# A change to a kernel

A Trainium2 kernel in raw Bass. Each change is traced through the code before it is run; then its result is given, and at the end why.

## The kernel

This version passes the check below. Parts that the changes do not touch are left out, as marked.

~~~python
from contextlib import ExitStack
import concourse.bass as bass
from concourse import mybir
F32 = mybir.dt.float32
BF16 = mybir.dt.bfloat16
F16 = mybir.dt.float16
U8 = mybir.dt.uint8
ALU = mybir.AluOpType
ACT = mybir.ActivationFunctionType
AX = mybir.AxisListType
B = 128
N = 128
D = 256
# ... lines 14 to 19 left out
SCALE = DH**-0.5
# ... lines 21 to 26 left out
def wait(eng, sem, count):
    if not isinstance(count, int) or count > 0:
        eng.wait_ge(sem, count)
class Chain:
    def __init__(self, eng, sem, per=0, missing=0):
        self.eng, self.sem, self.per, self.missing, self.n, self.at = eng, sem, per, missing, 0, 0
# ... lines 33 to 35 left out
    def mark(self, ins):
        ins.then_inc(self.sem, 1)
        self.n += 1
        return self.at + self.n
    def settle(self, count):
        self.eng.wait_ge(self.sem, count)
    def link(self, ins):
        self.settle(self.mark(ins))
# ... lines 44 to 52 left out
def program(nc, x, adj, adj_t, nodemask, w_qkv, w_out, b_out, w1_t, wv, bv, aw, ab, wk, bk, w3, a3, out):
    with ExitStack() as top:
        x_res = top.enter_context(nc.sbuf_tensor("x_res", [N, B, D], F32))
        ident = top.enter_context(nc.sbuf_tensor("ident", [128, 128], F32))
# ... lines 57 to 63 left out
def tools(nc, tag):
    ctx = ExitStack()
    def sb(name, shape, dt=F32):
        return ctx.enter_context(nc.sbuf_tensor(f"{tag}_{name}", shape, dt))
    def bank(name):
        return ctx.enter_context(nc.psum_tensor(f"{tag}_ps_{name}", [128, BANK], F32))
    return ctx, sb, bank
def layer0(nc, x_res, ident, consts, x, adj, nodemask, w_qkv, w_out, b_out):
# ... lines 72 to 74 left out
    ctx, sb, bank = tools(nc, "a")
    with ctx:
# ... lines 77 to 86 left out
        x_in = [sb(f"x_in{p}", [N, 2, D]) for p in range(2)]
        xb = [sb(f"xb{p}", [N, 2, D]) for p in range(2)]
        adj_in = [sb(f"adj_in{p}", [N, 2, N]) for p in range(2)]
# ... lines 90 to 121 left out
        sem = lambda name: ctx.enter_context(nc.semaphore(f"a_{name}"))
        w_loaded, zeroed, sel_made, mask_made, mask_turned, tables = map(sem, "w_loaded zeroed sel_made mask_made mask_turned tables".split())
        x_loaded = [sem(f"x_loaded{p}") for p in range(2)]
        adj_loaded = [sem(f"adj_loaded{p}") for p in range(2)]
        proj_done, projA, projD = map(sem, "proj_done projA projD".split())
        scores, max_done, exp_done, attn, turned, turned_sb = map(sem, "scores max_done exp_done attn turned turned_sb".split())
        ctx_done, ctx_lo, ctx_hi, out_done, res_done = map(sem, "ctx_done ctx_lo ctx_hi out_done res_done".split())
        e_done, gate_done, xb_done, var_done, rstd_done, ln_done = map(sem, "e_done gate_done xb_done var_done rstd_done ln_done".split())
        dve_chain = sem("dve_chain")
        w_most, w_spread, x_most_done, x_spread, scale_done = map(sem, "w_most w_spread x_most_done x_spread scale_done".split())
        X, QA, KA, QB, KB, V0, V1 = range(7)
# ... lines 133 to 138 left out
        def there(t, r):
            return not isinstance(t, int) or 2 * t + r < GROUPS
        def copied(eng, m, chunk):
            who, k = COPY[chunk]
            wait(eng, projA if who == "A" else projD, PER[who] * m + k)
        block = nc.Block()
        with block:
            @block.sync
            def _(sp):
                cols = w_qkv.rearrange("(k p) (h i d) -> p k i h d", p=128, i=3, d=DH)
                for k in range(KT):
                    for i in range(3):
                        sp.dma_start(w_raw[:, k, i * INNER:(i + 1) * INNER].rearrange("p (h d) -> p h d", d=DH), cols[:, k, i]).then_inc(w_loaded, 16)
                sp.dma_start(wout_sb[:], w_out.rearrange("(c p) n -> p c n", p=128)).then_inc(w_loaded, 16)
                sp.dma_start(b_bc[:], b_out.unsqueeze(0).to_broadcast([128, D])).then_inc(w_loaded, 16)
                sp.dma_start(mask_u8[:], nodemask).then_inc(w_loaded, 16)
                def load(t):
                    for p in range(2):
                        m = 2 * t + p
                        wait(sp, xb_done, m - 1)
                        wait(sp, proj_done, 7 * (m - 2) + 1)
                        sp.dma_start(x_in[p][:], x[bass.ds(2 * m, 2)].rearrange("g n d -> n g d")).then_inc(x_loaded[p], 16)
                        wait(sp, gate_done, m - 1)
                        sp.dma_start(adj_in[p][:], adj[bass.ds(2 * m, 2)].rearrange("g i j -> i g j")).then_inc(adj_loaded[p], 16)
                        sp.dma_start(mrow_in[p][:], nodemask[bass.ds(2 * m, 2)].unsqueeze(0).to_broadcast([N, 2, N])).then_inc(adj_loaded[p], 16)
                steps(sp, GROUPS // 2, load)
            @block.gpsimd
            def _(pool):
# ... lines 167 to 173 left out
                def add_bias(t, r):
                    m, p, k = group(t, r)
                    pool.wait_ge(x_loaded[p], 16 * (k + 1))
                    if isinstance(m, int) and m == 0:
                        pool.wait_ge(w_loaded, WEIGHTS)
                    wait(pool, res_done, 2 * m - 2)
                    nc.gpsimd.tensor_tensor(xb[p][:], x_in[p][:], b_bc[:].unsqueeze(1).to_broadcast([N, 2, D]), ALU.add).then_inc(xb_done, 1)
                def prepare(t, r):
                    m, p, k = group(t, r)
                    pool.wait_ge(adj_loaded[p], 32 * (k + 1))
                    pool.wait_ge(e_done, m + 1)
                    wait(pool, attn, 4 * (m - 1))
# ... lines 186 to 195 left out
                def rstd_of(g, p):
                    wait(pool, var_done, g + 1)
                    nc.gpsimd.tensor_tensor(rstd[p][:], veps[p][:], minus_half[:], ALU.pow).then_inc(rstd_done, 1)
                def spread(t, r):
# ... lines 200 to 202 left out
                    nc.gpsimd.partition_all_reduce(x_max[:], x_least[:], 128, bass.bass_isa.ReduceOp.max).then_inc(x_spread, 1)
# ... lines 204 to 224 left out
            def _(act):
# ... lines 226 to 244 left out
                def exp_adj(t, r):
                    m, p, k = group(t, r)
                    act.wait_ge(adj_loaded[p], 32 * (k + 1))
                    wait(act, gate_done, m)
                    nc.scalar.copy(mrow[:], mrow_in[p][:])
                    nc.scalar.activation(e_adj[:], adj_in[p][:], ACT.Exp, scale=-1.0).then_inc(e_done, 1)
                def exp_scores(u, p):
                    act.wait_ge(max_done, u + 1)
                    for h in range(UH):
                        last = nc.scalar.activation(prob[p][:, h, :], ps_score[p][:, h * N:(h + 1) * N], ACT.Exp,
                                                    bias=negmax[p][:, h:h + 1], scale=SCALE, accum_out=rowsum[p][:, h:h + 1])
# ... lines 256 to 262 left out
                def body(t):
                    for r in range(2):
                        for u in range(4):
# ... lines 266 to 268 left out
                            act.wait_ge(turned, unit + 1)
# ... lines 270 to 281 left out
            def _(dve):
                setup = Chain(dve, mask_made)
# ... lines 284 to 292 left out
                nc.vector.tensor_scalar(row_uniform[:], ps_out[0][:, 0:B], -LAMBDA / N, LAMBDA / N, ALU.mult, ALU.add).then_inc(tables, 1)
# ... lines 294 to 298 left out
                def magnitude(t, r):
                    m, p, k = group(t, r)
                    dve.wait_ge(x_loaded[p], 16 * (k + 1))
                    nc.vector.tensor_reduce(x_most[:], x_in[p][:], op=ALU.max, axis=AX.XY, apply_absolute_value=True).then_inc(x_most_done, 1)
                def scale_of(t, r):
# ... lines 304 to 307 left out
                    nc.vector.tensor_scalar(back[p][:], x_scale[:], w.scale[:], None, ALU.mult).then_inc(scale_done, 1)
                def copy_x_lo(t, r):
# ... lines 310 to 312 left out
                    nc.vector.scalar_tensor_tensor(out=xT_lo[:].rearrange(flat), in0=ps_proj[(r + X) % 2][:], scalar=x_inv[:],
                                                   in1=xT_hi[:].rearrange(flat), op0=ALU.mult, op1=ALU.subtract).then_inc(projD, 1)
                def copy_ka(t, r):
# ... lines 316 to 319 left out
                    nc.vector.tensor_scalar(kT[p][64:128, 0:2, :, 1, :], src[64:128], back[p][64:128, :], None, ALU.mult).then_inc(projD, 1)
# ... lines 321 to 323 left out
                def negated(u, p, found):
                    chain.settle(found)
                    nc.vector.tensor_scalar(negmax[p][:], top4[:], -SCALE, None, ALU.mult).then_inc(max_done, 1)
# ... lines 327 to 332 left out
                def weigh(p, gp, gg, found):
                    chain.settle(found)
                    for h in range(UH):
                        last = nc.vector.scalar_tensor_tensor(out=prob[p][:, h, :], in0=prob[p][:, h, :], scalar=rinv[:, h:h + 1],
                                                              in1=gate[gp][:, gg, :], op0=ALU.mult, op1=ALU.add)
                    last.then_inc(attn, 1)
                def residual(g, p, gg):
                    dve.wait_ge(out_done, g + 1)
                    nc.vector.tensor_tensor(y[gg][:], ps_out[gg][:, 0:D], xb[p][:, gg, :], ALU.add).then_inc(res_done, 1)
# ... lines 342 to 345 left out
                    nc.vector.tensor_scalar(veps[gg][:], mv[gg][:, 1:2], LN_EPS, None, ALU.add).then_inc(var_done, 1)
                def norm(g, gg):
                    dve.wait_ge(rstd_done, g + 1)
                    nc.vector.tensor_scalar(x_res[:, bass.ds(g, 1), :].rearrange("p a d -> p (a d)"), y[gg][:], mv[gg][:, 0:1], rstd[gg][:],
                                            ALU.subtract, ALU.mult).then_inc(ln_done, 1)
# ... lines 351 to 417 left out
            def _(pe):
# ... lines 419 to 421 left out
                def chunk(t, r, c):
                    m, p, k = group(t, r)
                    dst = ps_proj[(r + c) % 2]
                    if c < 2:
                        who, kth = COPY[c + 5]
                        wait(pe, projA if who == "A" else projD, PER[who] * (m - 1) + kth)
                    else:
                        copied(pe, m, c - 2)
                    if c == X:
                        pe.wait_ge(x_loaded[p], 16 * (k + 1))
                        for kt in range(KT):
                            for g in range(2):
                                last = nc.tensor.transpose(dst[:, (2 * kt + g) * N:(2 * kt + g + 1) * N],
                                                           x_in[p][:, g, kt * 128:(kt + 1) * 128], ident[:])
# ... lines 436 to 438 left out
                    else:
                        if c == QA:
                            copied(pe, m, X)
# ... lines 442 to 448 left out
                def score(t, r, u):
# ... lines 450 to 454 left out
                    wait(pe, exp_done, 4 * m + u - 1)
                    dst = ps_score[u % 2]
                    nc.tensor.matmul(dst[:], sel_bf[:, bass.ds(g, 1)].to_broadcast([B, 128]),
# ... lines 458 to 463 left out
                def turn(unit, u):
                    pe.wait_ge(attn, unit + 1)
                    wait(pe, turned_sb, unit)
                    for h in range(UH):
                        last = nc.tensor.transpose(ps_probT[:, h * N:(h + 1) * N], prob[u % 2][:, h, :], ident[:])
                    last.then_inc(turned, 1)
# ... lines 470 to 473 left out
                chunk(0, 1, X)
                chunk(0, 1, QA)
                turn(0, 0)
                def body(t):
                    for r in range(2):
                        n = 2 * t + r
                        for u in range(4):
# ... lines 481 to 491 left out
                            wait(pe, ctx_lo, unit)
                            wait(pe, ctx_hi, unit)
# ... lines 494 to 506 left out
                            if u % 2 == 0:
                                wait(pe, res_done, 2 * n + gg - 1)
# ... lines 509 to 515 left out
class Norm:
    def __init__(self, nc, sb, sem, consts):
# ... lines 518 to 524 left out
        self.shift = [sb(f"shift{p}", [N, 1]) for p in range(4)]
        self.y_done, self.var_done, self.rstd_done, self.ln_done = map(sem, "y_done var_done rstd_done ln_done".split())
# ... lines 527 to 532 left out
    def variance(self, chain, r, found):
        chain.settle(found)
        self.nc.vector.tensor_scalar(self.veps[r][:], self.mv[r][:, 1:2], LN_EPS, None, ALU.add).then_inc(self.var_done, 1)
    def root(self, pool, g, r):
# ... lines 537 to 539 left out
        self.nc.gpsimd.tensor_tensor(self.shift[r][:], self.mv[r][:, 0:1], self.rstd[r][:], ALU.mult)
        pool.drain()
        self.nc.gpsimd.tensor_tensor(self.shift[r][:], self.shift[r][:], self.minus_one[:], ALU.mult).then_inc(self.rstd_done, 1)
    def result(self, act, dst, g, r):
        act.wait_ge(self.rstd_done, g + 1)
        self.nc.scalar.activation(dst, self.y[r][:], ACT.Identity, bias=self.shift[r][:], scale=self.rstd[r][:]).then_inc(self.ln_done, 1)
class Split:
    def __init__(self, sb, tag, columns, groups, raw=None):
# ... lines 548 to 553 left out
        self.scale = sb(f"{tag}_scale", [128, n])
        self.inverse = sb(f"{tag}_inverse", [128, n])
    def magnitudes(self, nc):
        for i, (a, b) in enumerate(self.groups):
            last = nc.vector.tensor_reduce(self.most[:, i:i + 1], self.raw[:, :, a:b], op=ALU.max, axis=AX.XY, apply_absolute_value=True)
        return last
    def spread(self, nc):
        return nc.gpsimd.partition_all_reduce(self.scale[:], self.most[:], 128, bass.bass_isa.ReduceOp.max)
    def divide(self, nc, link):
        link(nc.vector.tensor_scalar(self.scale[:], self.scale[:], HEADROOM, TINY, ALU.mult, ALU.max))
        link(nc.vector.reciprocal(self.inverse[:], self.scale[:]))
        for i, (a, b) in enumerate(self.groups):
            link(nc.vector.tensor_scalar(self.hi[:, :, a:b], self.raw[:, :, a:b], self.inverse[:, i:i + 1], None, ALU.mult))
            link(nc.vector.scalar_tensor_tensor(out=self.lo[:, :, a:b], in0=self.raw[:, :, a:b], scalar=self.inverse[:, i:i + 1],
                                                in1=self.hi[:, :, a:b], op0=ALU.mult, op1=ALU.subtract))
def split_product(nc, dst, left, right):
    passes = [(kt, a, b) for kt in range(KT) for a, b in ((0, 0), (0, 1), (1, 0))]
    for i, (kt, a, b) in enumerate(passes):
        last = nc.tensor.matmul(dst, left[a][kt], right[b][kt], start=i == 0, stop=i == len(passes) - 1)
    return last
def graph_of(x_res, g):
    return x_res[:, bass.ds(g, 1), :].rearrange("p a d -> p (a d)")
class Feed:
    def __init__(self, nc, sb, sem, bank, ident, x_res, adj_t):
        self.nc, self.ident, self.x_res, self.adj_t = nc, ident, x_res, adj_t
        self.x_in = [sb(f"x_in{p}", [N, 2, D]) for p in range(2)]
        self.adj_in = [sb(f"adj_in{p}", [N, 2, N]) for p in range(2)]
        self.hi = [sb(f"xT_hi{p}", [128, KT, 2 * N], F16) for p in range(2)]
        self.lo = [sb(f"xT_lo{p}", [128, KT, 2 * N], F16) for p in range(2)]
        self.ps = bank("x")
# ... lines 584 to 599 stand in the diff
        pe.wait_ge(self.x_loaded[p], 16 * (k + 1))
        wait(pe, self.lo_done, m)
        for kt in range(KT):
            for g in range(2):
                last = self.nc.tensor.transpose(self.ps[:, (2 * kt + g) * N:(2 * kt + g + 1) * N],
                                                self.x_in[p][:, g, kt * 128:(kt + 1) * 128], self.ident[:])
        last.then_inc(self.turned, 1)
    def copy_hi(self, act, t, q):
        act.wait_ge(self.turned, 2 * t + q + 1)
        self.nc.scalar.copy(self.hi[q % 2][:].rearrange("p k n -> p (k n)"), self.ps[:]).then_inc(self.hi_done, 1)
    def copy_lo(self, dve, t, q):
        dve.wait_ge(self.hi_done, 2 * t + q + 1)
        flat = "p k n -> p (k n)"
        self.nc.vector.tensor_tensor(self.lo[q % 2][:].rearrange(flat), self.ps[:], self.hi[q % 2][:].rearrange(flat),
                                     ALU.subtract).then_inc(self.lo_done, 1)
    def graph(self, q, p):
        return [[w[q][:, kt, p * N:(p + 1) * N] for kt in range(KT)] for w in (self.hi, self.lo)]
def there(g):
    return not isinstance(g, int) or 0 <= g < B
def layer1(nc, x_res, ident, consts, adj_t, w1_t):
    DEG_EPS = 1e-6
    ctx, sb, bank = tools(nc, "b")
    with ctx:
        sem = lambda name: ctx.enter_context(nc.semaphore(f"b_{name}"))
# ... lines 624 to 630 left out
        w_loaded, w_most, w_spread, set_up, w_ready, proj_done, proj_sb, agg_done, z_done, dve_chain = map(
            sem, "w_loaded w_most w_spread set_up w_ready proj_done proj_sb agg_done z_done dve_chain".split())
        feed = Feed(nc, sb, sem, bank, ident, x_res, adj_t)
        ln = Norm(nc, sb, sem, consts)
        with nc.Block() as block:
            @block.sync
            def _(sp):
                halves = w1_t.rearrange("(h k p) o -> p k h o", h=2, p=128)
                for h in range(2):
                    sp.dma_start(w.raw[:, :, (1 - h) * D:(2 - h) * D], halves[:, :, h, :]).then_inc(w_loaded, 16)
                feed.load(sp, agg_done, 2)
            @block.gpsimd
            def _(pool):
                pool.wait_ge(w_most, 1)
                w.spread(nc).then_inc(w_spread, 1)
                def body(t):
                    for r in range(4):
                        g = 4 * t + r
                        if there(g - 1):
                            ln.root(pool, g - 1, (r - 1) % 4)
                steps(pool, B // 4, body)
                ln.root(pool, B - 1, 3)
            @block.scalar
            def _(act):
                feed.copy_hi(act, 0, 0)
                def body(t):
                    for r in range(4):
                        g = 4 * t + r
                        if r % 2 == 0 and there(g + 2):
                            feed.copy_hi(act, t, r // 2 + 1)
# ... lines 661 to 663 left out
                        wait(act, z_done, g - 1)
                        nc.scalar.mul(xw[r % 2][:, :, 0:D], ps_proj[r % 2][:].rearrange("p (h d) -> p h d", h=2), w.scale[:]).then_inc(proj_sb, 1)
                        if there(g - 3):
                            ln.result(act, graph_of(x_res, g - 3), g - 3, (r - 3) % 4)
                steps(act, B // 4, body)
                for r in range(1, 4):
                    ln.result(act, x_res[:, B - 4 + r, :], B - 4 + r, r)
                act.wait_ge(ln.ln_done, B)
            @block.vector
            def _(dve):
                dve.wait_ge(w_loaded, 32)
                w.magnitudes(nc).then_inc(w_most, 1)
                setup = Chain(dve, set_up)
                for p in range(2):
                    setup.link(nc.vector.memset(xw[p][:, :, D:D + 1], 1.0))
                dve.wait_ge(w_spread, 1)
                w.divide(nc, setup.link)
                nc.vector.memset(deg[:], 0.0).then_inc(w_ready, 1)
                feed.copy_lo(dve, 0, 0)
                feed.copy_lo(dve, 0, 1)
                chain = Chain(dve, dve_chain, per=4 * (2 + ln.MARKS), missing=ln.MARKS)
                def body(t):
                    chain.begin(t)
                    for r in range(4):
                        g, p, last = 4 * t + r, r % 2, (r - 1) % 4
                        stats = there(g - 1)
                        if p == 1 and there(g + 3):
                            feed.copy_lo(dve, t, r // 2 + 2)
                        dve.wait_ge(agg_done, g + 1)
                        floor = chain.mark(nc.vector.tensor_scalar(deg[:], ps_agg[p][:, D:D + 1], DEG_EPS, None, ALU.max))
                        if stats:
                            halves = ln.halves(dve, chain, g - 1, last)
# ... lines 696 to 700 left out
                        nc.vector.scalar_tensor_tensor(out=z[:], in0=ps_agg[p][:, 0:D], scalar=rdeg[:], in1=xw[p][:, 1, 0:D],
                                                       op0=ALU.mult, op1=ALU.add).then_inc(z_done, 1)
                        if stats:
                            whole = ln.whole(chain, last)
                        wait(dve, ln.ln_done, g - 3)
                        dve.wait_ge(z_done, g + 1)
                        nc.vector.scalar_tensor_tensor(out=ln.y[r][:], in0=z[:], scalar=0.0, in1=graph_of(x_res, g),
                                                       op0=ALU.max, op1=ALU.add).then_inc(ln.y_done, 1)
                        if stats:
                            ln.variance(chain, last, whole)
# ... lines 711 to 714 left out
                chain.settle(ln.halves(dve, chain, B - 1, 3))
                nc.vector.memset(deg[:], 0.0)
                ln.variance(chain, 3, ln.whole(chain, 3))
            @block.tensor
            def _(pe):
                def aggregate(t, r):
                    g, p, q = 4 * t + r, r % 2, r // 2 % 2
                    pe.wait_ge(proj_sb, g + 1)
                    wait(pe, z_done, g - 1)
                    if p == 0:
                        pe.wait_ge(feed.adj_loaded[q], 16 * (t + 1))
                    nc.tensor.matmul(ps_agg[p][:, 0:D + 1], feed.adj_in[q][:, p, :], xw[p][:, 0, :], start=True, stop=True).then_inc(agg_done, 1)
                feed.transpose(pe, 0, 0)
                pe.wait_ge(w_ready, 1)
                def body(t):
                    for r in range(4):
                        g, p, q = 4 * t + r, r % 2, r // 2
                        if p == 0:
                            pe.wait_ge(feed.lo_done, 2 * t + q + 1)
                            if there(g + 2):
                                feed.transpose(pe, t, q + 1)
                        wait(pe, proj_sb, g - 1)
                        split_product(nc, ps_proj[p][:], feed.graph(q, p), [[v[:, kt, :] for kt in range(KT)] for v in (w.hi, w.lo)]).then_inc(proj_done, 1)
                        if there(g - 1):
                            aggregate(t if r else t - 1, (r - 1) % 4)
                steps(pe, B // 4, body)
                aggregate(B // 4 - 1, 3)
def layer2(nc, x_res, ident, consts, adj_t, wv, bv, aw, ab, wk, bk):
    K = 3
    SLOPE = 0.2
    SUM_EPS = 1e-12
    ctx, sb, bank = tools(nc, "c")
    with ctx:
        sem = lambda name: ctx.enter_context(nc.semaphore(f"c_{name}"))
        S0 = K * D
        wa = Split(sb, "wa", D + 2, [(0, D), (D, D + 2)])
        wb = Split(sb, "wb", 2 * D, [(0, 2 * D)])
        wv_sb = sb("wv", [128, KT, D])
        aw_bc = sb("aw_bc", [128, 2, D])
        bv_bc = sb("bv_bc", [128, D])
# ... lines 755 to 779 stand in the diff
        WEIGHTS = 8 * 16
        with nc.Block() as block:
            @block.sync
            def _(sp):
                wk_v = wk.rearrange("c (k p) o -> c p k o", p=128)
                sp.dma_start(wa.raw[:, :, 0:D], wk_v[2]).then_inc(w_loaded, 16)
                sp.dma_start(wb.raw[:, :, 0:D], wk_v[0]).then_inc(w_loaded, 16)
                sp.dma_start(wb.raw[:, :, D:2 * D], wk_v[1]).then_inc(w_loaded, 16)
                sp.dma_start(wv_sb[:], wv.rearrange("(k p) o -> p k o", p=128)).then_inc(w_loaded, 16)
                sp.dma_start(aw_bc[:], aw.rearrange("(c o) a -> a c o", c=2).to_broadcast([128, 2, D])).then_inc(w_loaded, 16)
                sp.dma_start(bv_bc[:], bv.unsqueeze(0).to_broadcast([128, D])).then_inc(w_loaded, 16)
                sp.dma_start(bk_bc[:], bk.unsqueeze(0).to_broadcast([128, K, D])).then_inc(w_loaded, 16)
                sp.dma_start(ab_bc[:], ab.unsqueeze(0).to_broadcast([128, 1])).then_inc(w_loaded, 16)
                feed.load(sp, alpha_done, 2)
            @block.gpsimd
            def _(pool):
                pool.wait_ge(w_most, 1)
                wa.spread(nc)
                wb.spread(nc).then_inc(w_spread, 1)
                pool.wait_ge(w_ready, 1)
                def body(t):
                    for r in range(4):
# ... lines 802 to 810 stand in the diff
            def _(act):
                feed.copy_hi(act, 0, 0)
                act.wait_ge(w_ready, 1)
                def body(t):
                    for r in range(4):
# ... lines 816 to 822 stand in the diff
                        wait(act, h_done, g - 3)
# ... lines 824 to 832 stand in the diff
                act.wait_ge(ln.ln_done, B)
            @block.vector
            def _(dve):
                dve.wait_ge(w_loaded, WEIGHTS)
                setup = Chain(dve, set_up)
                for c in range(2):
                    for k in range(KT):
                        setup.link(nc.vector.tensor_tensor(prod[:], wv_sb[:, k, :], aw_bc[:, c, :], ALU.mult))
                        setup.link(nc.vector.reduce_sum(wa.raw[:, k, D + c:D + c + 1], prod[:], AX.X))
                wa.magnitudes(nc)
# ... lines 843 to 857 stand in the diff
                chain = Chain(dve, dve_chain, per=4 * (2 + ln.MARKS), missing=2 * 2 + 4 * ln.MARKS)
                def body(t):
                    chain.begin(t)
                    for r in range(4):
                        slot(t, r)
                    if not (isinstance(t, int) and t > 0):
# ... lines 864 to 915 stand in the diff
                        feed.copy_lo(dve, t, r // 2 + 1)
                steps(dve, B // 4, body, lead=2)
                chain.begin(B // 4)
                for r in range(4):
                    slot(B // 4, r, new=False)
            @block.tensor
            def _(pe):
                feed.transpose(pe, 0, 0)
                pe.wait_ge(w_ready, 1)
                def product1(g, r):
                    pe.wait_ge(alpha_done, g + 1)
                    pe.wait_ge(y2_sb, g + 1)
                    wait(pe, z_done, g)
                    nc.tensor.matmul(ps_ay[:, 0:D + 1], alpha[r][:], y2[r % 2][:], start=True, stop=True).then_inc(ay_done, 1)
                def product2(g, r):
                    pe.wait_ge(z_done, g + 1)
                    wait(pe, h_done, g)
                    nc.tensor.matmul(ps_az[:, 0:D], alpha[r][:], z[r % 2][:], start=True, stop=True).then_inc(az_done, 1)
                def body(t):
                    for r in range(4):
                        g, p, q = 4 * t + r, r % 2, r // 2
                        if p == 0:
                            pe.wait_ge(feed.lo_done, 2 * t + q + 1)
                            if there(g + 2):
                                feed.transpose(pe, t, q + 1)
                        wait(pe, y2_sb, g - 1)
                        split_product(nc, ps_a[p][:, 0:D + 2], feed.graph(q, p), [[v[:, kt, :] for kt in range(KT)] for v in (wa.hi, wa.lo)]).then_inc(a_done, 1)
# ... lines 943 to 949 stand in the diff
                        if there(g - 2):
                            product2(g - 2, (r - 2) % 4)
                steps(pe, B // 4, body)
                product1(B - 1, 3)
                product2(B - 2, 2)
                product2(B - 1, 3)
def layer3(nc, x_res, ident, consts, adj_t, w3, a3, out):
    SLOPE = 0.2
    NEG = -9000000000000000.0
    ctx, sb, bank = tools(nc, "d")
    with ctx:
        sem = lambda name: ctx.enter_context(nc.semaphore(f"d_{name}"))
        w = Split(sb, "w", D + 2, [(0, D), (D, D + 2)])
        a_bc = sb("a_bc", [128, 2, D])
        prod = sb("prod", [128, D])
        s_col = [sb(f"s_col{p}", [N, 2]) for p in range(2)]
        penalty = [sb(f"penalty{p}", [N, 2, N]) for p in range(2)]
        logit = sb("logit", [N, N])
        leaky = [sb(f"leaky{p}", [N, N]) for p in range(2)]
        top1 = sb("top1", [N, 1])
        negmax = [sb(f"negmax{p}", [N, 1]) for p in range(2)]
        e_att = [sb(f"e_att{p}", [N, N]) for p in range(2)]
        e_sum = [sb(f"e_sum{p}", [N, 1]) for p in range(2)]
# ... lines 973 to 981 left out
        ps_s = bank("s")
        ps_w = [bank(f"w{i}") for i in range(4)]
        ps_h = [bank(f"h{i}") for i in range(2)]
        w_loaded, w_most, w_spread, set_up, w_ready, minus_set, dve_chain = map(
            sem, "w_loaded w_most w_spread set_up w_ready minus_set dve_chain".split())
        w_done, s_done, s_turned, logit_done, max_done, e_done, weight_done, wh_sb, h_done, below_done, eh_done, pos_done, xm1_done, pen_done = map(
            sem, "w_done s_done s_turned logit_done max_done e_done weight_done wh_sb h_done below_done eh_done pos_done xm1_done pen_done".split())
        stored = [sem(f"stored{p}") for p in range(4)]
        feed = Feed(nc, sb, sem, bank, ident, x_res, adj_t)
        ln = Norm(nc, sb, sem, consts)
        with nc.Block() as block:
            @block.sync
            def _(sp):
                sp.dma_start(w.raw[:, :, 0:D], w3.rearrange("(k p) o -> p k o", p=128)).then_inc(w_loaded, 16)
                sp.dma_start(a_bc[:], a3.rearrange("(c o) a -> a c o", c=2).to_broadcast([128, 2, D])).then_inc(w_loaded, 16)
                feed.load(sp, pen_done, 1)
            @block.gpsimd
            def _(pool):
# ... lines 1000 to 1003 left out
                def store(g, r):
                    pool.wait_ge(eh_done, g + 1)
                    wait(pool, ln.ln_done, g - 3)
                    pool.wait_ge(pos_done, g + 1)
                    nc.gpsimd.tensor_tensor(ln.y[r][:], e_h[r % 2][:], pos[r % 2][:], ALU.add).then_inc(ln.y_done, 1)
                def slot(t, r, new=True):
                    g = 4 * t + r
                    if new:
                        wait(pool, pos_done, g - 3)
                        pool.wait_ge(minus_set, 1)
                        nc.gpsimd.tensor_tensor(xm1[r][:], graph_of(x_res, g), minus1[:], ALU.add).then_inc(xm1_done, 1)
                    if there(g - 3):
                        store(g - 3, (r - 3) % 4)
                    if there(g - 5):
                        ln.root(pool, g - 5, (r - 5) % 4)
# ... lines 1019 to 1022 left out
                for r in range(5):
                    slot(B // 4 + r // 4, r % 4, new=False)
            @block.scalar
            def _(act):
                for r in range(4):
                    act.sem_inc(stored[r], 16)
                feed.copy_hi(act, 0, 0)
                def slot(t, r, new=True):
                    g, p = 4 * t + r, r % 2
                    if new and p == 0 and there(g + 2):
                        feed.copy_hi(act, t, r // 2 + 1)
# ... lines 1034 to 1036 left out
                    if there(g - 2):
                        act.wait_ge(h_done, g - 1)
                        nc.scalar.activation(below[p][:], ps_h[p][:, 0:D], ACT.Relu, scale=-1.0).then_inc(below_done, 1)
                    if there(g - 7):
                        act.wait_ge(ln.ln_done, g - 6)
                        act.dma_start(out[bass.ds(g - 7, 1)].rearrange("a n d -> (a n) d"), o_sb[(r - 7) % 4][:]).then_inc(stored[(r - 7) % 4], 16)
                    if there(g - 6):
                        act.wait_ge(stored[(r - 6) % 4], 16 * (t - 1 if r >= 2 else t - 2) + 16)
                        ln.result(act, o_sb[(r - 6) % 4][:], g - 6, (r - 6) % 4)
                    if there(g - 2):
                        act.wait_ge(below_done, g - 1)
                        wait(act, ln.y_done, g - 3)
                        nc.scalar.activation(e_h[p][:], below[p][:], ACT.Exp, scale=-1.0).then_inc(eh_done, 1)
                    if new:
                        act.wait_ge(max_done, g + 1)
                        wait(act, h_done, g - 1)
                        nc.scalar.activation(e_att[p][:], leaky[p][:], ACT.Exp, bias=negmax[p][:], accum_out=e_sum[p][:]).then_inc(e_done, 1)
# ... lines 1054 to 1057 left out
                for r in range(7):
                    slot(B // 4 + r // 4, r % 4, new=False)
# ... lines 1060 to 1062 left out
            def _(dve):
                dve.wait_ge(w_loaded, 32)
                setup = Chain(dve, set_up)
                for c in range(2):
                    for k in range(KT):
                        setup.link(nc.vector.tensor_tensor(prod[:], w.raw[:, k, 0:D], a_bc[:, c, :], ALU.mult))
                        setup.link(nc.vector.reduce_sum(w.raw[:, k, D + c:D + c + 1], prod[:], AX.X))
                w.magnitudes(nc).then_inc(w_most, 1)
                dve.wait_ge(w_spread, 1)
                w.divide(nc, setup.link)
                nc.vector.memset(top1[:], 0.0).then_inc(w_ready, 1)
                feed.copy_lo(dve, 0, 0)
                chain = Chain(dve, dve_chain, per=4 * (3 + ln.MARKS), missing=1 + 4 * ln.MARKS)
                def slot(t, r, new=True):
                    g, p, q = 4 * t + r, r % 2, r // 2
                    if new and p == 0:
                        dve.wait_ge(feed.adj_loaded[q], 16 * (t + 1))
                        nc.vector.tensor_scalar(penalty[q][:], feed.adj_in[q][:], 0.5, NEG, ALU.is_le, ALU.mult).then_inc(pen_done, 1)
                    if new:
                        dve.wait_ge(w_done, g + 1)
                        nc.vector.tensor_scalar(s_col[p][:], ps_w[r][:, D:D + 2], w.scale[:, 1:2], None, ALU.mult).then_inc(s_done, 1)
                    if there(g - 4):
                        halves = ln.halves(dve, chain, g - 4, r)
                    if there(g - 1):
                        dve.wait_ge(e_done, g)
                        inverse = chain.mark(nc.vector.reciprocal(r_sum[:], e_sum[1 - p][:]))
                    if there(g - 3):
                        if there(g - 4):
                            chain.settle(halves)
                        wait(dve, ln.y_done, g - 4)
                        dve.wait_ge(xm1_done, g - 2)
                        dve.wait_ge(below_done, g - 2)
                        nc.vector.scalar_tensor_tensor(out=pos[1 - p][:], in0=ps_h[1 - p][:, 0:D], scalar=0.0, in1=xm1[(r - 3) % 4][:],
                                                       op0=ALU.max, op1=ALU.add).then_inc(pos_done, 1)
# ... lines 1097 to 1099 left out
                    if there(g - 1):
                        chain.settle(inverse)
                        nc.vector.tensor_scalar(weight[1 - p][:], r_sum[:], w.scale[:, 0:1], None, ALU.mult).then_inc(weight_done, 1)
                    if new:
                        dve.wait_ge(pen_done, 2 * t + q + 1)
                        dve.wait_ge(s_turned, g + 1)
                        nc.vector.scalar_tensor_tensor(out=logit[:], in0=ps_s[:, 0:N], scalar=s_col[p][:, 1:2], in1=penalty[q][:, p, :],
                                                       op0=ALU.add, op1=ALU.add).then_inc(logit_done, 1)
                        dve.wait_ge(logit_done, g + 1)
# ... lines 1109 to 1117 left out
                    if new:
                        chain.settle(most)
                        nc.vector.tensor_scalar(negmax[p][:], top1[:], -1.0, None, ALU.mult).then_inc(max_done, 1)
# ... lines 1121 to 1133 left out
            def _(pe):
                feed.transpose(pe, 0, 0)
                pe.wait_ge(w_ready, 1)
                def product(g, p):
                    pe.wait_ge(wh_sb, g + 1)
                    wait(pe, pos_done, g - 1)
                    nc.tensor.matmul(ps_h[p][:, 0:D], e_att[p][:], wh[p][:], start=True, stop=True).then_inc(h_done, 1)
                def project(t, r):
                    g, q = 4 * t + r, r // 2
                    if r % 2 == 0:
                        pe.wait_ge(feed.lo_done, 2 * t + q + 1)
                    wait(pe, wh_sb, g - 3)
# ... lines 1146 to 1148 left out
                def body(t):
                    for r in range(4):
                        g, p, q = 4 * t + r, r % 2, r // 2
                        pe.wait_ge(s_done, g + 1)
                        wait(pe, logit_done, g)
                        nc.tensor.transpose(ps_s[:, 0:N], s_col[p][:, 0:1].to_broadcast([N, N]), ident[:]).then_inc(s_turned, 1)
# ... lines 1155 to 1196 left out
~~~

## The check

Each version is built for the chip and then run in the instruction-level simulator with its race detector on. The run must end, and the outputs must be finite and agree with the reference within bounds. A version can fail by a data race, a semaphore race, a deadlock, NaN or inf, wrong values, a read of memory that it has not written, or a refusal by the build. The simulator fills memory that was never written with NaN and refuses most reads of bytes that still belong to an earlier tile.

## Change 1, to the kernel above

~~~diff
--- before.py
+++ after.py
@@ -584,16 +584,18 @@
         self.turned, self.hi_done, self.lo_done = map(sem, "x_turned x_hi x_lo".split())
         self.x_loaded = [sem(f"x_loaded{p}") for p in range(2)]
         self.adj_loaded = [sem(f"adj_loaded{p}") for p in range(2)]
-    def load(self, sp, adj_used, per_group, after=None):
+    def load(self, sp, adj_used, per_group):
+        def load_x(m, p):
+            wait(sp, self.turned, m - 1)
+            sp.dma_start(self.x_in[p][:], self.x_res[:, bass.ds(2 * m, 2), :]).then_inc(self.x_loaded[p], 16)
         def body(t):
             for p in range(2):
                 m = 2 * t + p
-                wait(sp, self.turned, m - 1)
-                sp.dma_start(self.x_in[p][:], self.x_res[:, bass.ds(2 * m, 2), :]).then_inc(self.x_loaded[p], 16)
+                if there(2 * m + 2):
+                    load_x(m + 1, 1 - p)
                 wait(sp, adj_used, per_group * (m - 1))
                 sp.dma_start(self.adj_in[p][:], self.adj_t[:, bass.ds(2 * m, 2), :]).then_inc(self.adj_loaded[p], 16)
-                if after:
-                    after(t, p)
+        load_x(0, 0)
         steps(sp, B // 4, body)
     def transpose(self, pe, t, q):
         m, p, k = 2 * t + q, q % 2, t + q // 2
@@ -755,25 +757,28 @@
         bk_bc = sb("bk_bc", [128, K, D])
         prod = sb("prod", [128, D])
         b_sum = sb("b_sum", [128, D])
-        shift = sb("shift", [128, 2])
+        shift = sb("shift", [128, 1])
+        low_scale = sb("low_scale", [128, 1])
         ab_bc = sb("ab_bc", [128, 1])
         y2 = [sb(f"y2{p}", [N, D + 1]) for p in range(2)]
         y01 = [sb(f"y01{p}", [N, 2, D]) for p in range(4)]
         s_col = [sb(f"s_col{p}", [N, 2]) for p in range(2)]
-        logit = sb("logit", [N, N])
-        leaky = sb("leaky", [N, N])
+        s_low = [sb(f"s_low{p}", [N, 1]) for p in range(2)]
+        shift_low = sb("shift_low", [128, 1])
+        e_high = [sb(f"e_high{p}", [N, N]) for p in range(2)]
+        e_low = [sb(f"e_low{p}", [N, N]) for p in range(2)]
         e_leaky = [sb(f"e_leaky{p}", [N, N]) for p in range(2)]
         alpha = [sb(f"alpha{p}", [N, N]) for p in range(4)]
         row = sb("row", [N, 1])
         rrow = [sb(f"rrow{p}", [N, 1]) for p in range(4)]
         z = [sb(f"z{p}", [N, D]) for p in range(2)]
-        h = sb("h", [N, D])
+        h = [sb(f"h{p}", [N, D]) for p in range(2)]
         ps_s, ps_ay, ps_az = bank("s"), bank("ay"), bank("az")
         ps_a = [bank(f"a{i}") for i in range(2)]
         ps_b = [bank(f"b{i}") for i in range(2)]
         w_loaded, w_most, w_spread, set_up, w_ready, dve_chain = map(sem, "w_loaded w_most w_spread set_up w_ready dve_chain".split())
-        a_done, b_done, y2_sb, y01_sb, y0_biased, s_done, s_turned, logit_done, leaky_done, e_done, alpha_done = map(
-            sem, "a_done b_done y2_sb y01_sb y0_biased s_done s_turned logit_done leaky_done e_done alpha_done".split())
+        a_done, b_done, y2_sb, y01_sb, y0_biased, s_done, s_turned, leaky_done, e_done, alpha_done = map(
+            sem, "a_done b_done y2_sb y01_sb y0_biased s_done s_turned leaky_done e_done alpha_done".split())
         ay_done, z_done, az_done, h_done = map(sem, "ay_done z_done az_done h_done".split())
         feed = Feed(nc, sb, sem, bank, ident, x_res, adj_t)
         ln = Norm(nc, sb, sem, consts)
@@ -802,9 +807,19 @@
                         g = 4 * t + r
                         pool.wait_ge(y01_sb, g + 1)
                         nc.gpsimd.tensor_tensor(y01[r][:, 0, :], y01[r][:, 0, :], b_sum[:], ALU.add).then_inc(y0_biased, 1)
+                        if there(g - 1):
+                            weigh(t if r else t - 1, (r - 1) % 4)
                         if there(g - 4):
                             ln.root(pool, g - 4, r)
+                def weigh(t, r):
+                    g = 4 * t + r
+                    wait(pool, h_done, g - 3)
+                    if r % 2 == 0:
+                        pool.wait_ge(feed.adj_loaded[r // 2], 16 * (t + 1))
+                    pool.wait_ge(leaky_done, g + 1)
+                    nc.gpsimd.tensor_tensor(alpha[r][:], e_leaky[r % 2][:], feed.adj_in[r // 2][:, r % 2, :], ALU.mult).then_inc(alpha_done, 1)
                 steps(pool, B // 4, body)
+                weigh(B // 4 - 1, 3)
                 for r in range(4):
                     ln.root(pool, B - 4 + r, r)
             @block.scalar
@@ -816,7 +831,10 @@
                         g = 4 * t + r
                         if r % 2 == 0 and there(g + 2):
                             feed.copy_hi(act, t, r // 2 + 1)
-                        act.wait_ge(s_done, g + 1)
+                        p = r % 2
+                        act.wait_ge(a_done, g + 1)
+                        nc.scalar.activation(s_low[p][:], ps_a[p][:, D:D + 1], ACT.Identity, bias=shift_low[:], scale=low_scale[:])
+                        nc.scalar.activation(s_col[p][:], ps_a[p][:, D:D + 2], ACT.Identity, bias=shift[:], scale=wa.scale[:, 1:2]).then_inc(s_done, 1)
                         wait(act, ay_done, g - 1)
                         nc.scalar.mul(y2[r % 2][:, 0:D], ps_a[r % 2][:, 0:D], wa.scale[:, 0:1]).then_inc(y2_sb, 1)
                         act.wait_ge(b_done, g + 1)
@@ -824,9 +842,10 @@
                         nc.scalar.mul(y01[r][:].rearrange("p c d -> p (c d)"), ps_b[r % 2][:], wb.scale[:]).then_inc(y01_sb, 1)
                         if there(g - 5):
                             ln.result(act, graph_of(x_res, g - 5), g - 5, (r - 5) % 4)
-                        act.wait_ge(leaky_done, g + 1)
-                        wait(act, alpha_done, g - 1)
-                        nc.scalar.activation(e_leaky[r % 2][:], leaky[:], ACT.Exp).then_inc(e_done, 1)
+                        act.wait_ge(s_turned, g + 1)
+                        wait(act, leaky_done, g - 1)
+                        nc.scalar.activation(e_high[p][:], ps_s[:, 0:N], ACT.Exp, bias=s_col[p][:, 0:1])
+                        nc.scalar.activation(e_low[p][:], ps_s[:, 0:N], ACT.Exp, bias=s_low[p][:], scale=SLOPE).then_inc(e_done, 1)
                 steps(act, B // 4, body, lead=2)
                 for g in range(B - 5, B):
                     ln.result(act, x_res[:, g, :], g, g % 4)
@@ -843,15 +862,16 @@
                 wb.magnitudes(nc).then_inc(w_most, 1)
                 setup.link(nc.vector.tensor_tensor(prod[:], aw_bc[:, 0, :], aw_bc[:, 1, :], ALU.add))
                 setup.link(nc.vector.tensor_tensor(prod[:], prod[:], bv_bc[:], ALU.mult))
-                setup.link(nc.vector.reduce_sum(shift[:, 0:1], prod[:], AX.X))
-                setup.link(nc.vector.tensor_tensor(shift[:, 0:1], shift[:, 0:1], ab_bc[:], ALU.add))
-                setup.link(nc.vector.memset(shift[:, 1:2], 0.0))
+                setup.link(nc.vector.reduce_sum(shift[:], prod[:], AX.X))
+                setup.link(nc.vector.tensor_scalar(shift[:], shift[:], ab_bc[:], 0.5, ALU.add, ALU.mult))
+                setup.link(nc.vector.tensor_scalar(shift_low[:], shift[:], SLOPE, None, ALU.mult))
                 setup.link(nc.vector.tensor_tensor(b_sum[:], bk_bc[:, 0, :], bk_bc[:, 1, :], ALU.add))
                 setup.link(nc.vector.tensor_tensor(b_sum[:], b_sum[:], bk_bc[:, 2, :], ALU.add))
                 for p in range(2):
                     setup.link(nc.vector.memset(y2[p][:, D:D + 1], 1.0))
                 dve.wait_ge(w_spread, 1)
                 wa.divide(nc, setup.link)
+                setup.link(nc.vector.tensor_scalar(low_scale[:], wa.scale[:, 1:2], SLOPE, None, ALU.mult))
                 wb.divide(nc, setup.link)
                 nc.vector.memset(row[:], 0.0).then_inc(w_ready, 1)
                 feed.copy_lo(dve, 0, 0)
@@ -864,52 +884,40 @@
                         chain.end(t)
                 def slot(t, r, new=True):
                     g, p = 4 * t + r, r % 2
-                    r1, r2, r3, r4 = (r - 1) % 4, (r - 2) % 4, (r - 3) % 4, r
+                    r2, r3, r4 = (r - 2) % 4, (r - 3) % 4, r
                     if there(g - 1):
                         dve.wait_ge(e_done, g)
-                        if r1 % 2 == 0:
-                            dve.wait_ge(feed.adj_loaded[r1 // 2], 16 * ((t if r else t - 1) + 1))
-                        nc.vector.tensor_tensor(alpha[r1][:], e_leaky[1 - p][:], feed.adj_in[r1 // 2][:, 1 - p, :], ALU.mult).then_inc(alpha_done, 1)
+                        wait(dve, alpha_done, g - 2)
+                        nc.vector.tensor_tensor(e_leaky[1 - p][:], e_high[1 - p][:], e_low[1 - p][:], ALU.max).then_inc(leaky_done, 1)
                     if there(g - 2):
                         dve.wait_ge(ay_done, g - 1)
                         floor = chain.mark(nc.vector.tensor_scalar(row[:], ps_ay[:, D:D + 1], SUM_EPS, None, ALU.add))
                     if there(g - 3):
                         dve.wait_ge(az_done, g - 2)
                         dve.wait_ge(y0_biased, g - 2)
-                        nc.vector.scalar_tensor_tensor(out=h[:], in0=ps_az[:, 0:D], scalar=rrow[r3][:], in1=y01[r3][:, 0, :],
+                        nc.vector.scalar_tensor_tensor(out=h[1 - p][:], in0=ps_az[:, 0:D], scalar=rrow[r3][:], in1=y01[r3][:, 0, :],
                                                        op0=ALU.mult, op1=ALU.add).then_inc(h_done, 1)
                     if there(g - 2):
                         chain.settle(floor)
                         inverse = chain.mark(nc.vector.reciprocal(rrow[r2][:], row[:]))
-                    if new:
-                        dve.wait_ge(a_done, g + 1)
-                        nc.vector.scalar_tensor_tensor(out=s_col[p][:], in0=ps_a[p][:, D:D + 2], scalar=wa.scale[:, 1:2], in1=shift[:],
-                                                       op0=ALU.mult, op1=ALU.add).then_inc(s_done, 1)
                     if there(g - 4):
                         halves = ln.halves(dve, chain, g - 4, r4)
                     if there(g - 2):
                         chain.settle(inverse)
                         nc.vector.scalar_tensor_tensor(out=z[p][:], in0=ps_ay[:, 0:D], scalar=rrow[r2][:], in1=y01[r2][:, 1, :],
                                                        op0=ALU.mult, op1=ALU.add).then_inc(z_done, 1)
-                    if new:
-                        dve.wait_ge(s_turned, g + 1)
-                        nc.vector.tensor_scalar(logit[:], ps_s[:, 0:N], s_col[p][:, 0:1], None, ALU.add).then_inc(logit_done, 1)
                     if there(g - 3):
                         if there(g - 4):
                             chain.settle(halves)
                         wait(dve, ln.ln_done, g - 6)
                         dve.wait_ge(h_done, g - 2)
-                        nc.vector.scalar_tensor_tensor(out=ln.y[r3][:], in0=h[:], scalar=0.0, in1=graph_of(x_res, g - 3),
+                        nc.vector.scalar_tensor_tensor(out=ln.y[r3][:], in0=h[1 - p][:], scalar=0.0, in1=graph_of(x_res, g - 3),
                                                        op0=ALU.max, op1=ALU.add).then_inc(ln.y_done, 1)
                     elif there(g - 4):
                         chain.settle(halves)
                         nc.vector.memset(row[:], 0.0)
                     if there(g - 4):
                         whole = ln.whole(chain, r4)
-                    if new:
-                        dve.wait_ge(logit_done, g + 1)
-                        nc.vector.scalar_tensor_tensor(out=leaky[:], in0=logit[:], scalar=SLOPE, in1=logit[:],
-                                                       op0=ALU.mult, op1=ALU.max).then_inc(leaky_done, 1)
                     if there(g - 4):
                         ln.variance(chain, r4, whole)
                     if new and p == 0 and there(g + 2):
@@ -943,7 +951,7 @@
                         wait(pe, y01_sb, g - 1)
                         split_product(nc, ps_b[p][:], feed.graph(q, p), [[v[:, kt, :] for kt in range(KT)] for v in (wb.hi, wb.lo)]).then_inc(b_done, 1)
                         pe.wait_ge(s_done, g + 1)
-                        wait(pe, logit_done, g)
+                        wait(pe, e_done, g)
                         nc.tensor.transpose(ps_s[:, 0:N], s_col[p][:, 1:2].to_broadcast([N, N]), ident[:]).then_inc(s_turned, 1)
                         if there(g - 1):
                             product1(g - 1, (r - 1) % 4)
~~~

### Trace

**Step 1, the hunks in order.**
- (a) `Feed.load`: `after` is dropped. `load_x(m + 1, 1 - p)` now goes before the adjacency load of pair m. Touches `x_in`, `adj_in`, `turned`, `x_loaded`, in layers 1 to 3.
- (b) layer2 buffers: `shift` becomes [128,1]. New are `low_scale`, `shift_low`, `s_low`, `e_high` and `e_low`. `h` becomes two buffers, and `logit` and `leaky` go. Semaphore `logit_done` goes.
- (c) Pool: new `weigh` writes `alpha`, increments `alpha_done`.
- (d) ACT: makes `s_low` and `s_col` from `ps_a`, increments `s_done`.
- (e) ACT: two Exp from `ps_s`, increments `e_done`.
- (f) setup: halved shift, `shift_low`, `low_scale`.
- (g) DVE slot: max into `e_leaky`, `leaky_done`; `h[1 - p]`; three blocks removed.
- (h) PE: `wait(pe, e_done, g)` before writing `ps_s`.

**Step 2, (a): can a load overwrite `x_in` too soon?** `load_x(m,p)` waits `turned >= m - 1`, so pairs 0..m-2 are transposed, and m-2 is the previous owner of `x_in[p]`. Trips: `load_x(0,0)` has no wait. At m=0, `load_x(1,1)` waits 0, which is skipped. At m=1, `load_x(2,0)` waits 1, so pair 0 has left `x_in[0]`. A middle case, m=20: `load_x(21,1)` waits 20, so pair 19 is transposed. The transpose of pair m-2 itself waited for `x_loaded[p]`, so two DMAs never share that semaphore in flight.

On the last trip, t=31, p=1, `there(128)` is false if t is an integer. The body of `steps` is left out. `if there(g + 2)` guards `copy_hi` and `transpose` by the same kind of test, and those would run one pair past the end if the last trip were symbolic. They would then ask for a pair that the loads shown here never bring, so a peeled last trip is the reading that the printed lines need.

**Step 3, (a): does the new order on the SP queue close a cycle?** Adjacency m now stands behind `turned >= m`. Pair m-1 is transposed by PE at the start of pair m-2, needing `x_in` of m-1 and `lo_done`, not adjacency m. In turn x of m+1 stands behind adjacency m-1, which waits for the users of pairs up to m-3. PE wants x of m+1 at graph 2m. In layer 1 `agg_done` 2(m-2) is reached by graph 2m-4. In layer 3 `pen_done` m-2 comes from pairs up to m-3. No cycle.

**Step 4, (b): space and names.** `e_high` and `e_low` add 2048 bytes and the second `h` 1024; `logit` and `leaky` free 1024. Net growth is about 2 KiB per partition. `x_res` is 131072 bytes and the other visible layer2 buffers are near 58000, about 185 KiB of the roughly 208 usable by the Trainium skill's SBUF page. No printed line still names `logit`, `leaky` or `logit_done` in layer2.

**Step 5, (f): is the arithmetic the same?** The old logit was s0 + shift + s1, with column 1 shifted by zero. Now both columns receive (sum + `ab_bc`)·0.5, and their sum holds the full shift. `s_low` is 0.2 times column 0, and `scale=SLOPE` multiplies the transposed column: exp(0.2·l). Exp is increasing, so max(exp(l), exp(0.2 l)) equals exp(max(l, 0.2 l)). The old code also took Exp without subtracting a maximum, so positive logits overflow no sooner. `low_scale` is made after `wa.divide`, whose scale is linked. All these precede `w_ready`, which ACT awaits.

**Step 6, (d): reads of `ps_a` and hazards on `s_low`, `s_col`.** ACT waits `a_done >= g+1` before reading. PE rewrites `ps_a[p]` for g only after `y2_sb >= g-1`, the `mul` of g-2, which follows both activations on ACT's strict FIFO. DVE no longer touches that bank.

Is the same-engine read of `s_col` as a bias stale? `e_high` waits `s_turned >= g+1`, and PE made that only after `s_done >= g+1`, attached to the `s_col` activation itself. `s_low` was issued just before `s_col` on that FIFO, so the same path covers it. For overwriting: `a_done >= g+1` follows PE's transpose of g-1, which waited `e_done >= g-1`, so the Exp of g-2 has read its biases. PE's own read of `s_col` for g-2 precedes that transpose.

**Step 7, (e) and (h): `ps_s`.** PE waits `e_done >= g`, so both Exp of g-1 have read the bank before it is rewritten: g=0 none, g=1 waits 1, g=127 waits 127. ACT waits `s_turned >= g+1`. No two engines meet there.

**Step 8, (e) and (g): `e_high`, `e_low`, `e_leaky`.** ACT at g overwrites parity p after `leaky_done >= g-1`, so graph g-2 has been taken. DVE slot g waits `e_done >= g` and writes `e_leaky[1 - p]` for g-1 after `alpha_done >= g-2`, so graph g-3, the former owner, is consumed. At slot 128, `there(127)` is true and `e_done` reaches 128. `h[1 - p]` has the parity of g-3, and its reader waits `h_done >= g-2`.

**Step 9, (c): `alpha` and adjacency.** `weigh` for g waits `leaky_done >= g+1`. It waits `h_done >= g-3`, so h of g-4 exists, hence `product2(g-4)` is done and `alpha[r]` is free. For graph 4 this is 1; for 127 it is 124. An odd graph relies on the even one's `adj_loaded` wait on the same queue. SP refills `adj_in` for m after `alpha_done >= 2(m-1)`, now raised by the reader itself on completion over all cores. All operands are SBUF. The Pool's neighbours, the `y01` add and `ln.root`, share no bytes with it.

**Step 10, (g): did a removed wait order anything else?** `copy_lo` at even g overwrites `lo` of pair m-1, last read by PE at g-1. It waits `hi_done`, whose `copy_hi` waited for the transpose at PE trip g, later than those products. So the removed `a_done` and `s_turned` waits are not needed there. The chain marks (`floor`, `inverse`, the norm marks) are unchanged, so `per` and `missing` still hold.

**Step 11: a cycle across engines?** PE at g, `product1(g-1)`, needs `alpha_done` g from Pool trip g. That needs `y01_sb` g+1 (ACT g, after PE's `b_done` g+1, already issued) and `leaky_done` g from the head of slot g. The head needs `e_done` g from ACT g-1, and slot g-1 complete. ACT g-1 needs `s_turned` g and `rstd_done` for g-6 (Pool g-2). Slot g-1 needs `ay_done` g-2 and `az_done` g-3, both from PE g-2. ACT g before `y01` needs `ay_done` g-1 (PE g-1) and `h_done` g-3 (slot g-1). Every edge leads backwards. Pool's `root(g-4)` needs slot g, which asks only `y0_biased` g-2 and `alpha_done` g-2 of Pool. At the tail, `weigh` of 127 needs `leaky_done` 128 from slot 128 and `h_done` 124 from slot 126. `product1(127)` needs `z_done` 127 from slot 128. It drains.

**Step 12, weighing.** No fault was found. The riskiest new access is ACT's bias read of its own `s_col` and `s_low`, closed by `act.wait_ge(s_turned, g + 1)` through PE's `pe.wait_ge(s_done, g + 1)`. The residual doubt lies in the unprinted `steps` and its peeled last trip. The forecast is a pass.

Verdict before the run: it passes the check (chance of passing: 86 in 100).

### Result

The version passed the check.

## Why change 1 passed

A near version failed with a data race:

~~~text
RaceCondition: Single-core race (core 0)
WRITE(c_h) without proper synchronization with prior op READ(c_h) which is DVE instruction #4421, but this WRITE is only synchronized with DVE instructions through #4420.
Prior Instruction I-4011 : DVE TensorScalarPtr wait:S[c_h_done]>=1 out=[dt.float32@c_y0_set:[[256, 128], [1, 256]]] in=[dt.float32@c_h_set:[[256, 128], [1, 256]], 0, dt.float32@x_res_set:[[32768, 128], [1, 256]]] op0=AluOpType.max reverse0=False op1=AluOpType.add reverse1=False apply_transpose=False is_tensor_scalar_addr=False is_scalar_tensor_tensor=True is_tensor_tensor_scan=False negate_second_output=False  update:S[c_y_done]++1
[cut]
~~~

From that version to this one:

~~~diff
--- before.py
+++ after.py
@@ -773,5 +773,5 @@
         rrow = [sb(f"rrow{p}", [N, 1]) for p in range(4)]
         z = [sb(f"z{p}", [N, D]) for p in range(2)]
-        h = sb("h", [N, D])
+        h = [sb(f"h{p}", [N, D]) for p in range(2)]
         ps_s, ps_ay, ps_az = bank("s"), bank("ay"), bank("az")
         ps_a = [bank(f"a{i}") for i in range(2)]
@@ -896,5 +896,5 @@
                         dve.wait_ge(az_done, g - 2)
                         dve.wait_ge(y0_biased, g - 2)
-                        nc.vector.scalar_tensor_tensor(out=h[:], in0=ps_az[:, 0:D], scalar=rrow[r3][:], in1=y01[r3][:, 0, :],
+                        nc.vector.scalar_tensor_tensor(out=h[1 - p][:], in0=ps_az[:, 0:D], scalar=rrow[r3][:], in1=y01[r3][:, 0, :],
                                                        op0=ALU.mult, op1=ALU.add).then_inc(h_done, 1)
                     if there(g - 2):
@@ -912,5 +912,5 @@
                         wait(dve, ln.ln_done, g - 6)
                         dve.wait_ge(h_done, g - 2)
-                        nc.vector.scalar_tensor_tensor(out=ln.y[r3][:], in0=h[:], scalar=0.0, in1=graph_of(x_res, g - 3),
+                        nc.vector.scalar_tensor_tensor(out=ln.y[r3][:], in0=h[1 - p][:], scalar=0.0, in1=graph_of(x_res, g - 3),
                                                        op0=ALU.max, op1=ALU.add).then_inc(ln.y_done, 1)
                     elif there(g - 4):
~~~

Moving `leaky_done` most threatens `h`. In the kernel before the change, the leaky op was issued after the `ln.y` read of `h`. ACT's Exp waited on it, and the next slot's `dve.wait_ge(e_done, g)` therefore covered that read. Now `leaky_done` is raised at the slot head, before the read.

With one `h`, the message names the `ln.y` op with `c_h_done>=1` and `c_y0`: slot 3, graph 0. The unordered write is likely graph 1's, in slot 4. Its waits reach DVE only through #4420, likely slot 3's `z`: `product1` and `product2` wait `z_done`, and `z` precedes #4421. Slot 3 has no `there(g - 4)`, so no variance settle follows the read; from slot 4 on, `ln.variance(chain, r4, whole)` likely covers it.

With `h[1 - p]`, slot g's write meets the read of slot g-2. `dve.wait_ge(az_done, g - 2)` follows `product2(g - 3)`, which waited `z_done >= g-2`, raised in slot g-1 after that read. Slot 5: `az_done >= 3`, hence `z_done >= 3` from slot 4, after slot 3's read.

The rule comes from the message (same-engine reuse on DVE needs a wait or an explicit drain reaching the reader); the Trainium skill's VectorE page gives a neighbouring case, that the drain after a Vector operation does not make a same-engine read-after-write safe. A chip is not run.

The trace in hindsight. The pass was forecast without testing the access that mattered. Step 8 closes `h` with "its reader waits `h_done >= g-2`", which orders the read after the write; it never asks what orders the next write after that read. Step 10 asks whether a removed wait ordered anything else but tests only `lo`, missing the path through `leaky_done` and `e_done`. Step 12 ranks `s_col` and `s_low` riskiest. Its closing line is sound, but the near run broke at `h`. Step 2 rests on the left-out `steps`; the pass settles that doubt for the simulator, and likewise the left-out shapes behind step 4's sum.

To carry over. When an increment moves earlier in an engine's slot, list the earlier reads that its wait chain used to cover, and test the next write of each single buffer, including the first trips where guarded settles are absent.
